# A change to a kernel

A Trainium2 kernel in raw Bass. Each change is traced through the code before it is run; then its result is given, and at the end why.

## The inputs

From the reference program:

~~~python
kernel_name = 'mk_gnn_preln_d4_gnn_r8_d6eeb2'
~~~

The reference program's inputs, by name, type and shape:

~~~text
x: float32 [1250, 512]
src: int32 [21250]
dst: int32 [21250]
edge_attr_128: float32 [21250, 128]
edge_weight: float32 [21250]
edge_weight1: float32 [21250, 1]
L0_gnn_W_self: float32 [512, 512]
L0_gnn_W_neigh: float32 [512, 512]
L0_gnn_bias: float32 [512]
L0_gnn_gamma: float32 [512]
L0_gnn_beta: float32 [512]
L1_gnn_W1: float32 [512, 256]
L1_gnn_b1: float32 [256]
L1_gnn_W2: float32 [256, 512]
L1_gnn_b2: float32 [512]
L2_gnn_W1: float32 [512, 640]
L2_gnn_b1: float32 [512]
L2_gnn_W2: float32 [512, 512]
L2_gnn_b2: float32 [512]
L2_gnn_W_ih: float32 [1536, 512]
L2_gnn_W_hh: float32 [1536, 512]
L2_gnn_b_ih: float32 [1536]
L2_gnn_b_hh: float32 [1536]
L2_gnn_gamma: float32 [512]
L2_gnn_beta: float32 [512]
L2_gnn_run_mean: float32 [512]
L2_gnn_run_var: float32 [512]
L3_gnn_W: float32 [512, 512]
L3_gnn_b: float32 [512]
~~~

## The kernel

This version passes the check below. Parts that the changes do not touch are left out, as marked.

~~~python
from contextlib import ExitStack
import numpy as np
import concourse.bass as bass
from concourse import mybir
F32 = mybir.dt.float32
I32 = mybir.dt.int32
F32R = mybir.dt.float32r
BF16 = mybir.dt.bfloat16
ALU = mybir.AluOpType
ACT = mybir.ActivationFunctionType
AX_X = mybir.AxisListType.X
P = 128
N = 1250
E = 21250
D = 512
DH = 256
DE = 128
NT = -(-N // P)
KT = D // P
LAST = N - (NT - 1) * P
# ... lines 21 to 25 left out
CELLS = NT * NT
# ... lines 27 to 30 left out
AW = CELLS * P
SPARE = 2
SPAN = 512 // (CELLS + 1)
SPANS = -(-J // SPAN)
EW = DE + 4
LN_EPS = 1e-5
# ... lines 37 to 54 left out
def build_gnn(nc, x_in, src_in, dst_in, attr_in, w_in, w1_in, w_self, w_neigh, b0, gamma0, beta0,
# ... lines 56 to 70 left out
    adj3_dram = nc.dram_tensor("adj3", (P, AW), F32, kind="Internal").ap()
    w1e_dram = nc.dram_tensor("wt_w1e", (P, D), F32, kind="Internal").ap()
    with ExitStack() as ctx:
# ... lines 74 to 92 left out
        agg_low = sb_behind(2 * AW - 8 * D, "agg_low", [P, 2, KT, P], F32R)
        spare_high = sb_behind(over_rows, "spare_high", [P, 9, D], F32R)
        arena = sb("arena", [P, 2 * AW + 3 * NT * D])
        adj = arena[:, 0:2 * AW]
        matrices = arena[:, 0:3 * AW].rearrange("p (m f) -> p m f", m=3)
        nodes = arena[:, 2 * AW:].rearrange("p (a t d) -> p a t d", a=3, t=NT)
        xs = nodes[:, 0]
        h = nodes[:, 1]
        g = arena[:, 2 * AW + 2 * NT * D:]
        ws_high = sb_under("ws_high", [P, 2, KT, D], F32R)
        ws = sb("ws", [P, 2, KT, D])
# ... lines 104 to 115 left out
        stats = sb("stats", [P, 6])
        mv = sb("mv", [P, NT, 2])
        rstd = sb("rstd", [P, NT])
        one_mv = sb("one_mv", [P, 2])
        one_rstd = sb("one_rstd", [P, 1])
# ... lines 121 to 131 left out
        adj3 = adj.rearrange("p (m c d) -> p m c d", m=2, c=CELLS)
        wst = g[:, 0:2 * KT * 640].rearrange("p (b k f) -> p b k f", b=2, k=KT)
        B1 = CELLS + 1
        B2 = NT + 1
# ... lines 136 to 140 left out
        def sort_part(words, dt=F32):
            a = adj[:, scur[0]:scur[0] + words]
# ... lines 143 to 153 left out
        oh = sort_part(B2 * J // 2, BF16).rearrange("p (b j) -> p b j", b=B2)
        cs = sort_part(B2 * J // 2, BF16).rearrange("p (b j) -> p b j", b=B2)
        sel = sort_part(B2 * J)
        assert scur[0] <= 2 * AW
        xf = xs.rearrange("p t d -> p (t d)")
# ... lines 159 to 177 left out
        ptot = temp(B2)
        pcum = temp(B2)
        before = temp(B1)
# ... lines 181 to 190 left out
        assert GROUP * P + GROUP // 2 * 3 * P <= arena.shape[1] - 3 * AW
        spare = arena[:, 3 * AW:]
# ... lines 193 to 201 left out
        b2_wide = hf[:, 2 * KT * D:2 * KT * D + D].rearrange("p (k f) -> p k f", k=KT)
        c_out = hf[:, 2 * KT * D + D:2 * KT * D + 2 * D]
        b2_col = vec[:, 0, 0:KT]
        early = adj[:, 0:6 * D].rearrange("p (b f) -> p b f", b=6)
        he, ye = early[:, 0:4], early[:, 4:6]
# ... lines 207 to 215 left out
        w2_sb = ws[:, 1].rearrange("p k f -> p (k f)")[:, KT * DH:KT * DH + 2 * D].rearrange("p (k f) -> p k f", k=2)
        r2 = g.rearrange("p (t f) -> p t f", t=NT)
        gru_w = adj[:, low.shape[1]:low.shape[1] + 6 * KT * D].rearrange("p (b k f) -> p b k f", b=6, k=KT)
        gru_end = low.shape[1] + 6 * KT * D
        acur = [gru_end]
        def adj_part(words):
            a = adj[:, acur[0]:acur[0] + words]
# ... lines 223 to 226 left out
        erow_far = ws[:, 1].rearrange("p k f -> p (k f)")[:, 0:GROUP * EW].rearrange("p (c f) -> p c f", c=GROUP)
# ... lines 228 to 239 left out
        acur[0] = 2 * AW - 8 * D
# ... lines 241 to 245 left out
        adj_part3 = adj[:, at3:at3 + 2 * NT * P].rearrange("p (b s d) -> p b s d", b=2, s=NT)
# ... lines 247 to 277 left out
        totals_ready = sem("totals_ready")
        order_ready = [sem(f"order_ready{k}") for k in range(2)]
        sorted_all = sem("sorted_all")
        vec_folded = sem("vec_folded")
        x1_ready = sem("x1_ready")
        square_ready, root_ready = sem("square_ready"), sem("root_ready")
        sums_clear = sem("sums_clear")
        for_act, act_read = sem("for_act"), sem("act_read")
# ... lines 286 to 293 left out
        x_free = sem("x_free")
# ... lines 295 to 301 left out
        b2_loaded, b2_ready = sem("b2_loaded"), sem("b2_ready")
        xe_loaded = [sem(f"xe_loaded{k}") for k in range(NT)]
        he_ready = sem("he_ready")
# ... lines 305 to 319 left out
        turned, turned_read = sem("turned"), sem("turned_read")
        hot_distance = sem("hot_distance")
        edge_mm, msg_added, high_ready, msg_ready = sem("edge_mm"), sem("msg_added"), sem("high_ready"), sem("msg_ready")
        hot_ready, summed, sums_added = sem("hot_ready"), sem("summed"), sem("sums_added")
        gru_loaded = sem("gru_loaded")
        weight_high, weight_low = sem("weight_high"), sem("weight_low")
        p_high, p_low = sem("p_high"), sem("p_low")
        w3_high, w3_low, agg_low_ready = sem("w3_high"), sem("w3_low"), sem("agg_low_ready")
        part_turned, part_high, part_low = sem("part_turned"), sem("part_high"), sem("part_low")
        b1_loaded = sem("b1_loaded")
        w1e_loaded = sem("w1e_loaded")
        vec2_loaded = sem("vec2_loaded")
        gate_in, gate_out = sem("gate_in"), sem("gate_out")
        x_done = sem("x_done")
# ... lines 334 to 348 stand in the diff
        for t in range(NT):
            h1_jobs += ([("h1T", t + 1)] if t + 1 < NT else []) + [("g1", t)]
        act_jobs += h1_jobs + [("a1T", t) for t in range(NT)]
        act_jobs += [("h2T", t) for t in range(NT)]
        act_jobs += [("agg3T", t) for t in range(NT)]
        A = numbered(act_jobs)
        dve_jobs = ["before", "total"] + [("slot", n) for n in range(len(SUMMED) - 1)] + ["prefix2", "tables"] + [("ys", t) for t in range(NT)]
        def sums_then(a, y):
            order = [(a, 0), (a, 1)]
            for t in range(NT):
                order += ([(a, t + 2)] if t + 2 < NT else []) + [(y, t)]
            return order
        dve_jobs += [("y0", t) for t in range(NT)]
        dve_jobs += [("x1", t) for t in range(NT)] + sums_then("a1", "y1")
# ... lines 363 to 367 left out
        root_jobs = [("he", t) for t in range(NT)]
# ... lines 369 to 371 left out
        ROOT = numbered(root_jobs)
# ... lines 373 to 375 left out
        wj = {b: A[("w", b, KT - 1 if b else 4)] + 1 for b in range(len(blocks))}
        raw_src = {"w1h": w1_2, "ih0": w_ih, "ih1": w_ih, "ih2": w_ih, "hh0": w_hh, "hh1": w_hh,
                   "hh2": w_hh, "w3": w_3, "self": w_self, "neigh": w_neigh}
# ... lines 379 to 387 left out
        def store_weights(sp, n):
            sp.wait_ge(act_read, wj[n])
            if n == 0:
                sp.dma_start(w1e_dram, tiles[:, 0]).then_inc(wt_stored[0], 16)
            sp.dma_start(wt_dram[blocks[n][0]], ws[:, n % 2].rearrange("p k f -> p (k f)")).then_inc(wt_stored[n % 2], 16)
        @block.sync
        def _(sp):
            def column(dst, src1d, done):
                sp.dma_start(dst[:, 0:JV], src1d[0:JV * P].rearrange("(p j) -> p j", j=JV)).then_inc(done, 16)
                sp.dma_start(dst[0:REST, JV:JV + 1], src1d[JV * P:E].rearrange("(p j) -> p j", j=1)).then_inc(done, 16)
            sp.wait_ge(const_ready, 1)
            column(srci, src_in, ends_loaded)
            column(dsti, dst_in, ends_loaded)
            column(wt_t, w_in, edges_loaded)
            column(w1t_t, w1_in.rearrange("e a -> (e a)"), edges_loaded)
            sp.wait_ge(zero_ready, 1)
            zc = (CELL_CHUNKS + SPARE) * 4
            sp.dma_start(cell_rows.rearrange("(p c) w -> p (c w)", p=P), h.rearrange("p t d -> p (t d)")[:, 0:zc]).then_inc(cells_zeroed, 16)
            for k in range(KT):
                sp.dma_start(b2_col[:, k:k + 1], b2_2[k * P:(k + 1) * P].rearrange("(p a) -> p a", a=1)).then_inc(b2_loaded, 16)
            zd = (DST_CHUNKS + SPARE) * EW
            part = zd // 6
            dz = dst_rows.rearrange("(p c) w -> p (c w)", p=P)
# ... lines 411 to 416 stand in the diff
                raw = raw_src[name]
                sp.dma_start(wst[:, n % 2, :, 0:wide],
                             raw[third * D:(third + 1) * D, :].rearrange("(o p) f -> p o f", p=P)).then_inc(raw_loaded[n % 2], 16)
                if n == 3:
                    sp.wait_ge(zeroed, 16 * 6)
                    sp.dma_start(w2_raw, w2_2.rearrange("(o p) f -> p o f", p=P)).then_inc(w2_loaded, 16)
                if 1 <= n <= len(stored_blocks):
                    store_weights(sp, n - 1)
                if n == len(blocks) - 1:
# ... lines 426 to 436 stand in the diff
                    sp.dma_start(wt_dram[f"m{gate}"], m_out.rearrange("p k f -> p (k f)")).then_inc(m_stored, 16)
                    sp.dma_start(c_dram[gate], c_out).then_inc(m_stored, 16)
            for t in range(1, NT + 2):
                if t <= NT:
                    sp.wait_ge(act_read, A[("zs", t - 1)] + 1)
                    sp.dma_start(z_dram[:, (t - 1) * D:t * D], he[:, (t - 1) % 4]).then_inc(he_stored[(t - 1) % 4], 16)
                if t >= 2:
                    sp.wait_ge(dve_read, V[("ys", t - 2)] + 1)
                    sp.dma_start(ys_dram[:, (t - 2) * D:(t - 1) * D], ye[:, t % 2]).then_inc(ye_stored[t % 2], 16)
            sp.wait_ge(c_scattered[0], 16 * SPAN * (SPANS // 2))
            sp.wait_ge(c_scattered[1], 16 * (J - SPAN * (SPANS // 2)))
            sp.dma_start(free[:, 0:CELL_CHUNKS * 4],
                         cell_rows.rearrange("(p c) w -> p (c w)", p=P)[:, 0:CELL_CHUNKS * 4]).then_inc(cells_loaded, 16)
            edge_v = attr_in[0:JV * P, :].rearrange("(p j) f -> p j f", j=JV)
# ... lines 451 to 455 left out
            sp.dma_start(ws[:].rearrange("p b k f -> p (b k f)"), z_dram[:, 0:2 * KT * D]).then_inc(z_loaded[0], 16)
# ... lines 457 to 474 left out
            edges3 = [0, NT * D, (NT + 2 * KT) * D, 2 * NT * D, AW]
# ... lines 476 to 487 left out
            for t in range(NT - 1):
                sp.dma_start(xs[:, t], x_in[t * P:(t + 1) * P, :]).then_inc(xe_loaded[t], 16)
            edge_turn(EARLY, False)
            sp.wait_ge(x_free, 2)
            sp.dma_start(xs[0:LAST, NT - 1], x_in[(NT - 1) * P:N, :]).then_inc(xe_loaded[NT - 1], 16)
# ... lines 493 to 499 left out
            sp.dma_start(b1_v, b1_2.rearrange("(a f) -> a f", a=1).to_broadcast([P, D])).then_inc(b1_loaded, 16)
            for v, row in ((bx_v, b_ih[0:D]), (by_v, b_ih[D:2 * D]), (bz_v, b_ih[2 * D:3 * D]),
                           (bw_v, b_hh[2 * D:3 * D]), (sc_v, gamma2), (sh_v, beta2)):
                sp.dma_start(v, row.rearrange("(a f) -> a f", a=1).to_broadcast([P, D])).then_inc(vec2_loaded, 16)
            sp.dma_start(mean_v, mean2.rearrange("(a f) -> a f", a=1).to_broadcast([P, D])).then_inc(vec2_loaded, 16)
# ... lines 505 to 508 left out
            sp.dma_start(var_v, var2.rearrange("(a f) -> a f", a=1).to_broadcast([P, D])).then_inc(vec2_loaded, 16)
            sp.dma_start(vec[:, 0], b_hh[0:D].rearrange("(a f) -> a f", a=1).to_broadcast([P, D])).then_inc(vec2_loaded, 16)
            sp.dma_start(vec[:, 1], b_hh[D:2 * D].rearrange("(a f) -> a f", a=1).to_broadcast([P, D])).then_inc(vec2_loaded, 16)
# ... lines 512 to 542 left out
            sp.dma_start(vec[:, 2], b_3.rearrange("(a f) -> a f", a=1).to_broadcast([P, D])).then_inc(vec_loaded, 16)
# ... lines 544 to 549 left out
            sp.dma_start(ws[:, 0].rearrange("p k f -> p (k f)"), wt_dram["w3"]).then_inc(w3_loaded, 16)
# ... lines 551 to 553 left out
            for t in range(NT):
                n = P if t + 1 < NT else LAST
                sp.wait_ge(x_done, t + 1)
                sp.dma_start(out[t * P:t * P + n, :], xs[0:n, t]).then_inc(stored, 16)
            sp.wait_ge(stored, 16 * NT)
        @block.gpsimd
        def _(pool):
# ... lines 561 to 637 left out
            def weights_turn(i, with_column=None, chunks=TURN):
                for q in range(chunks // 2):
                    pool.wait_ge(dst_hot, TURN // 2 * i + q + 1)
                    hot = ohd(2 * q, 2)
                    nc.gpsimd.tensor_tensor(hot[:, :, 1:3], hot[:, :, 0:1].to_broadcast([P, 2, 2, P]),
                                            cellm[:, bass.ds(TURN * i + 2 * q, 2), 2:4].unsqueeze(3).to_broadcast([P, 2, 2, P]),
                                            ALU.mult).then_inc(weighted, 1)
# ... lines 645 to 688 left out
        def _(act):
            def copy_job(job, dst, src=None):
                act.wait_ge(for_act, A[job] + 1)
                b = act_bank(job)
                nc.scalar.copy(dst, b[:, 0:src] if src else b[:]).then_inc(act_read, 1)
            def root(job, ap):
                act.wait_ge(square_ready, ROOT[job] + 1)
                nc.scalar.activation(ap, ap, ACT.Sqrt).then_inc(root_ready, 1)
            act.wait_ge(edges_loaded, 16 * 4)
            nc.scalar.copy(pay1[:, :, 2], wt_t)
            nc.scalar.copy(pay1[:, :, 3], w1t_t).then_inc(weights_copied, 1)
            for n in range(len(blocks)):
                m = n - 2
                if 0 <= m < len(stored_blocks):
# ... lines 703 to 717 stand in the diff
                        copy_job(("m", gate, k), m_out[:, k])
                    copy_job(("c", gate), c_out)
            def flat(t4):
                return t4.rearrange("p k n -> p (k n)")
            def one_hot_sources():
                def turn(i, chunks=TURN):
                    for q in range(chunks // 2):
                        at_least(act, block_done, TURN * i + 2 * q - 6)
                        for k in (2 * q, 2 * q + 1):
                            ins = nc.scalar.activation(ohs[:, k], iota1[:], ACT.Abs,
                                                       bias=cellm[:, bass.ds(TURN * i + k, 1), 0:1].rearrange("p a w -> p (a w)"))
                        ins.then_inc(src_distance, 1)
                        act.wait_ge(src_distance, TURN // 2 * i + q + 1)
                        two = ohs[:, 2 * q:2 * q + 2].rearrange("p c s -> p (c s)")
# ... lines 732 to 737 left out
            for t in range(NT):
# ... lines 739 to 741 left out
                if t + 2 < NT:
                    root(("he", t + 2), one_rstd[:])
                if t:
                    copy_job(("zs", t - 1), he[:, (t - 1) % 4])
            copy_job(("zs", NT - 1), he[:, (NT - 1) % 4])
            act.wait_ge(cells_loaded, 16)
            act.wait_ge(for_act, wj[len(blocks) - 1])
# ... lines 749 to 758 left out
            def g1_scaled(t):
# ... lines 760 to 762 left out
                nc.scalar.activation(g1[:, t], act_bank(("g1", t))[:, 0:DH], ACT.Copy,
                                     scale=dinv[:, t:t + 1]).then_inc(act_read, 1)
            for t in range(NT):
                if t == DINV_AFTER:
                    copy_job("deg1", deg[:, NT:2 * NT], NT)
                root(("y0", t), one_rstd[:])
# ... lines 769 to 777 left out
                root(("h1", t), rstd[:, t:t + 1])
# ... lines 779 to 783 left out
                nc.scalar.activation(h[:, t], xs[:, t], ACT.Relu, bias=mv[:, t, 0:1], scale=rstd[:, t:t + 1]).then_inc(h_ready, 1)
                if t == DINV_AFTER:
                    root("dinv", dinv[:])
# ... lines 787 to 790 left out
            nc.scalar.dma_start(ws[:, 0].rearrange("p k f -> p (k f)"), wt_dram["w1h"]).then_inc(p_loaded, 16)
            nc.scalar.dma_start(vec[:, 1], b2_1.rearrange("(a f) -> a f", a=1).to_broadcast([P, D])).then_inc(vec_loaded, 16)
# ... lines 793 to 796 left out
            nc.scalar.dma_start(vec[:, 0, 0:DH], b1_1.rearrange("(a f) -> a f", a=1).to_broadcast([P, DH])).then_inc(vec_loaded, 16)
# ... lines 798 to 802 left out
            for k in range(KT):
                nc.scalar.copy(w1h_high[:, k], ws[:, 0, k]).then_inc(p_high, 1)
# ... lines 805 to 808 left out
            for t in range(NT):
# ... lines 810 to 815 left out
                root(("n1", t), one_rstd[:])
                if t == NT - 1:
                    h2_turned(2)
                root(("h2", t), one_rstd[:])
            for t in range(3, NT):
                h2_turned(t)
                if t == BN_AFTER + 4:
                    root("bn", var_v)
# ... lines 824 to 877 left out
            for t in range(NT):
# ... lines 879 to 897 left out
                root(("h3", t), one_rstd[:])
# ... lines 899 to 905 left out
            for k in range(KT):
                nc.scalar.copy(ws_high[:, 1, k], ws[:, 0, k]).then_inc(w3_high, 1)
# ... lines 908 to 913 left out
        def _(pe):
            def to_act(job):
                at_least(pe, act_read, A[job] - 3)
# ... lines 917 to 920 left out
            def turn_tile(job, tile):
                b = to_act(job)
                k = tile.shape[-1] // P
                for q in range(k):
                    ins = nc.tensor.transpose(b[:, q * P:(q + 1) * P], tile[:, q * P:(q + 1) * P], ident[:])
                ins.then_inc(for_act, 1)
            def sort_products(job, cols):
                b = to_dve(job)
                nc.tensor.matmul(b[:, 0:cols], tri, ptot[:, 0:cols], start=True, stop=True)
                nc.tensor.matmul(b[:, 128:128 + cols], onesq, ptot[:, 0:cols], start=True, stop=True).then_inc(for_dve, 1)
            def linear(job, parts, wide):
# ... lines 932 to 934 left out
                for x, w in parts:
                    for k in range(x.shape[1]):
                        ins = nc.tensor.matmul(b[:, 0:wide], x[:, k], w[:, k], start=m == 0, stop=m == n - 1)
                        m += 1
                ins.then_inc(done, 1)
            def turn_weights(n):
                pe.wait_ge(raw_loaded[n % 2], 16 * (n // 2 + 1))
                for k in range(5 if n == 0 else KT):
                    b = to_act(("w", n, k))
                    f = (k * P) % 640
                    for o in range(KT):
                        ins = nc.tensor.transpose(b[:, o * P:(o + 1) * P], wst[:, n % 2, o, f:f + P], ident[:])
                    ins.then_inc(for_act, 1)
# ... lines 948 to 951 left out
            def count_span(g):
                n = columns(g) * B1
                for job, left in (("before", later[:, SPANS - 1 - g:SPANS - 1 - g + P]), ("total", ones_b)):
                    ins = nc.tensor.matmul(dve_bank(job)[:, 0:n], left, hot_span(g, columns(g)), start=g == 0, stop=g == SPANS - 1)
                    if g == SPANS - 1:
                        ins.then_inc(for_dve, 1)
            def rank_spans(n):
                b = to_dve(("slot", n))
                first, last = SUMMED[n], SUMMED[n + 1]
                pe.wait_ge(sums1_ready, n + 1)
                nc.tensor.matmul(b[:, 0:(last - first) * B1], below, sums1[:, first:last].rearrange("p g b -> p (g b)"),
                                 start=True, stop=False)
                for g in range(first, last):
                    ins = nc.tensor.matmul(b[:, (g - first) * B1:(g - first + 1) * B1], row_of[:, g], base_b,
                                           start=False, stop=g == last - 1)
                ins.then_inc(for_dve, 1)
            pe.wait_ge(sort_const, 1)
            for q in range(len(O_PARTS) - 1):
                pe.wait_ge(hot1_ready, q + 1)
                for g in range(O_PARTS[q], O_PARTS[q + 1]):
                    count_span(g)
            pe.wait_ge(const_ready, 8)
            pe.wait_ge(base_ready, 1)
            for n in range(len(blocks)):
                if n < 2:
                    rank_spans(n)
                elif n == 2:
                    rank_spans(2)
# ... lines 980 to 1004 stand in the diff
            nc.tensor.matmul(b[0:1, P:2 * P], tabf[:, 1:2], ident[:], start=True, stop=True)
            nc.tensor.matmul(b[0:1, 2 * P:3 * P], tabf[:, 2:3], ident[:], start=True, stop=True)
            nc.tensor.matmul(b[0:1, 3 * P:4 * P], tabf[:, 3:4], ident[:], start=True, stop=True).then_inc(for_dve, 1)
            def build_blocks():
                def turn(i, chunks=TURN):
                    for k in range(chunks):
                        at_least(pe, block_added, TURN * i + k - 3)
                        if k % 2 == 0:
                            pe.wait_ge(src_hot, TURN // 2 * i + k // 2 + 1)
                            pe.wait_ge(weighted, TURN // 2 * i + k // 2 + 1)
                        nc.tensor.matmul(pb[k % 4][:, 0:3 * P], ohs[:, k], ohd(k, 1).rearrange("p a m d -> p (a m d)"),
                                         start=True, stop=True).then_inc(block_done, 1)
                turn(0)
# ... lines 1018 to 1020 left out
            pe.wait_ge(he_ready, 1)
            turn_tile(("hsT", 0), he[:, 0])
            for t in range(NT):
                if t + 1 < NT:
                    pe.wait_ge(he_ready, t + 2)
                    turn_tile(("hsT", t + 1), he[:, (t + 1) % 4])
                pe.wait_ge(act_read, A[("hsT", t)] + 1)
                linear(("ys", t), [(hT[:, t % 2], ws[:, 1])], D)
                linear(("zs", t), [(hT[:, t % 2], ws[:, 0])], D)
# ... lines 1030 to 1032 left out
            def sum_neighbours(job, blocks_of, rows_of, wide):
                b = to_dve(job)
                for s in range(NT):
                    ins = nc.tensor.matmul(b[:, 0:wide], blocks_of[:, s], rows_of[:, s, 0:wide],
                                           start=s == 0, stop=s == NT - 1)
                ins.then_inc(for_dve, 1)
            def sum0(t, tiles_of):
                b = to_dve(("y0", t))
                for s in tiles_of:
                    ins = nc.tensor.matmul(b[:], matrix(0, t)[:, s], ws[:, s // KT, s % KT] if s < 2 * KT else h[:, s],
                                           start=s == 0, stop=s == NT - 1)
                if tiles_of[-1] == NT - 1:
                    ins.then_inc(for_dve, 1)
            def degrees(m):
                pe.wait_ge(deg_ready, m + 1)
                b = to_act(f"deg{m}")
                for t in range(NT):
                    ins = nc.tensor.matmul(b[:, t:t + 1], deg_parts[:, m, t], ones[:], start=True, stop=True)
                ins.then_inc(for_act, 1)
# ... lines 1052 to 1062 left out
            def linear_h1(t):
                if t == 0:
                    pe.wait_ge(w_loaded, 32)
                pe.wait_ge(act_read, A[("h1T", t)] + 1)
# ... lines 1067 to 1079 left out
            pe.wait_ge(act_read, A[("g1", NT - 1)] + 1)
# ... lines 1081 to 1090 left out
            for t in range(NT):
# ... lines 1092 to 1099 left out
                pe.wait_ge(act_read, A[("a1T", t)] + 1)
                linear(("y1", t), [(a1T[:, t % 2], w2_sb)], D)
            def linear_parts(job, left_high, left_low, right_high, right_low):
                b = to_dve(job)
                for k in range(KT):
                    nc.tensor.matmul(b[:], left_high[:, k], right_high[:, k], start=k == 0, stop=False)
                    nc.tensor.matmul(b[:], left_high[:, k], right_low[:, k], start=False, stop=False)
                    ins = nc.tensor.matmul(b[:], left_low[:, k], right_high[:, k], start=False, stop=k == KT - 1)
                ins.then_inc(for_dve, 1)
# ... lines 1109 to 1163 left out
            def turn_part(kind, t, tile):
# ... lines 1165 to 1167 left out
                for q in range(KT):
                    ins = nc.tensor.transpose(b[:, q * P:(q + 1) * P], tile[:, q * P:(q + 1) * P], ident[:])
                ins.then_inc(part_turned, 1)
# ... lines 1171 to 1175 left out
            def three_products(t, job, parts, b, first, last):
                bank = to_dve((job, t)) if first else dve_bank((job, t))
                for k in range(KT):
# ... lines 1179 to 1183 left out
                    ins = nc.tensor.matmul(bank[:], parts[1][:, k], high_w, start=False, stop=last and k == KT - 1)
                if last:
                    ins.then_inc(for_dve, 1)
# ... lines 1187 to 1198 left out
            def sum_rows3(t, rows_of, first, last):
                b = to_dve(("agg3", t)) if first else dve_bank(("agg3", t))
                pe.wait_ge(low3, PARTS3[("matrix", t)] + 1)
                for k in rows_of:
                    if t == 0:
                        pe.wait_ge(low3, PARTS3[("row", k)] + 1)
                    for left, right in ((0, 0), (0, 1), (1, 0)):
                        ins = nc.tensor.matmul(b[:], a3[:, t % 2, left, k], h3[:, right, k],
                                               start=first and k == rows_of[0] and left + right == 0,
                                               stop=last and k == rows_of[-1] and left == 1)
                if last:
                    ins.then_inc(for_dve, 1)
# ... lines 1211 to 1230 left out
        def _(dve):
            chain = [0]
            def link(ins):
                chain[0] += 1
                ins.then_inc(step, 1)
                dve.wait_ge(step, chain[0])
# ... lines 1237 to 1246 left out
            link(vts(row_p, pidx[:, 0:1], float(HALF), float(-HALF), ALU.is_ge, ALU.mult))
# ... lines 1248 to 1253 left out
            link(vstt(cell_b[:, 0:J], dt_f, float(NT), st_f, ALU.mult, ALU.add))
            dve.sem_inc(sort_const, 1)
            for q in range(len(O_PARTS) - 1):
                c = slice(SPAN * O_PARTS[q], min(SPAN * O_PARTS[q + 1], J))
                n = c.stop - c.start
                vtt(oh1[:, c], iob[:, 0:B1].unsqueeze(1).to_broadcast([P, n, B1]),
                    cell_b[:, c].unsqueeze(2).to_broadcast([P, n, B1]), ALU.is_equal).then_inc(hot1_ready, 1)
            vts(row_of, iob_f[:, 0:SPANS].unsqueeze(2).to_broadcast([P, SPANS, P]), row_p, None, ALU.is_equal)
# ... lines 1262 to 1266 left out
            vts(pay1[:, :, 0], st_f, 1.0, -1.0, ALU.add, ALU.mult)
# ... lines 1268 to 1271 left out
            nc.vector.tensor_reduce(before, whole(dve_bank("before")), AX_X, ALU.add).then_inc(dve_read, 1)
# ... lines 1273 to 1280 left out
            link(vtt(offs, endp, nsup, ALU.subtract))
            link(nc.vector.memset(offs[:, B1 - 1:B1], float(CELL_CHUNKS)))
            link(vstt(before, offs, float(P), before, ALU.mult, ALU.add))
# ... lines 1284 to 1299 left out
            def pick_spans(n):
# ... lines 1301 to 1303 left out
                for span in range(first, last):
                    k = min(SPAN, J - SPAN * span)
                    ins = vtt(picked[:, span % 2, 0:k],
                              b[:, (span - first) * B1:(span - first + 1) * B1].unsqueeze(1).to_broadcast([P, k, B1]),
                              oh1[:, SPAN * span:SPAN * span + k], ALU.mult)
                    if span < last - 1:
                        link(ins)
                    else:
                        ins.then_inc(dve_read, 1)
# ... lines 1313 to 1319 left out
                link(vtt(own5[:, :, d:], own5[:, :, d:], same5[:, :, d:], ALU.add))
            for n in range(len(BATCHES) - 1):
                c = slice(SPAN * BATCHES[n], min(SPAN * BATCHES[n + 1], J))
                for m in range(SUMMED.index(BATCHES[n]), SUMMED.index(BATCHES[n + 1])):
                    if 2 <= m < len(SUMMED) - 2:
                        sum_spans(m + 1)
                    pick_spans(m)
                link(vtt(t_i[:, c], sum_a[:, c], own[:, c], ALU.add))
                link(vts(t_j[:, c], t_i[:, c], 7, None, ALU.arith_shift_right))
                link(vts(t_i[:, c], t_i[:, c], P - 1, None, ALU.bitwise_and))
                link(nc.vector.tensor_copy(sum_a[:, c], t_i[:, c]))
                link(nc.vector.tensor_copy(sum_b[:, c], t_j[:, c]))
                link(vstt(sum_a[:, c], sum_a[:, c], float(CELL_CHUNKS + SPARE), sum_b[:, c], ALU.mult, ALU.add))
                nc.vector.tensor_copy(idx1[:, c], sum_a[:, c]).then_inc(order_ready[0], 1)
                if n == 0:
                    sum_spans(1)
                    sum_spans(2)
            for col in range(3):
                link(vts(cmp_t[:, 0:CELLS], endp[:, 0:CELLS], pidx[:, col:col + 1], None, ALU.is_le))
                link(nc.vector.tensor_reduce(tabf[:, col:col + 1], cmp_t[:, 0:CELLS], AX_X, ALU.add))
            link(vts(tabf[:, 0:3], tabf[:, 0:3], float(CELLS - 1), float(P), ALU.min, ALU.mult))
            dve.wait_ge(b2_loaded, 16 * KT)
            nc.vector.tensor_copy(b2_wide, b2_col.unsqueeze(2).to_broadcast([P, KT, P])).then_inc(b2_ready, 1)
            nc.vector.tensor_copy(pay2[:].bitcast(I32)[:, :, 0], srci)
            link(vts(pay2[:, :, 1], dt_f, 1.0, -1.0, ALU.add, ALU.mult))
            def places(buckets, bucket_of, chunks, unit, job, idx, tab_cols, width, ready):
                ohb, csb = oh[:, 0:buckets], cs[:, 0:buckets]
                link(vtt(ohb, iob[:, 0:buckets].unsqueeze(2).to_broadcast([P, buckets, J]),
                         bucket_of.unsqueeze(1).to_broadcast([P, buckets, J]), ALU.is_equal))
                flat_oh = ohb.rearrange("p b j -> p (b j)")
                flat_cs = csb.rearrange("p b j -> p (b j)")
                link(nc.vector.tensor_tensor_scan(flat_cs, flat_oh, flat_oh, 0.0, ALU.add, ALU.max))
                link(nc.vector.tensor_copy(pcum[:, 0:buckets], csb[:, :, J - 1]))
                nc.vector.tensor_copy(ptot[:, 0:1], pcum[:, 0:1])
                vtt(ptot[:, 1:buckets], pcum[:, 1:buckets], pcum[:, 0:buckets - 1],
                    ALU.subtract).then_inc(totals_ready, 1)
                b = dve_bank(job)
                dve.wait_ge(for_dve, V[job] + 1)
                link(vts(cnts[:, 0:buckets], b[:, 128:128 + buckets], float(unit - 1), None, ALU.add))
                link(nc.vector.tensor_copy(cnti[:, 0:buckets], cnts[:, 0:buckets]))
# ... lines 1360 to 1363 left out
                link(vtt(offs[:, 0:buckets], endp[:, 0:buckets], nsup[:, 0:buckets], ALU.subtract))
                link(vts(offs[:, 0:buckets], offs[:, 0:buckets], float(unit), None, ALU.mult))
                link(nc.vector.memset(offs[:, buckets - 1:buckets], float(chunks * P)))
                link(vtt(offs[:, 0:buckets], offs[:, 0:buckets], b[:, 0:buckets], ALU.add))
                link(vtt(offs[:, 0:buckets], offs[:, 0:buckets], pcum[:, 0:buckets], ALU.subtract))
                link(vtt(offs[:, 0:buckets], offs[:, 0:buckets], ptot[:, 0:buckets], ALU.add))
                ins = vts(offs[:, 0:buckets], offs[:, 0:buckets], -1.0, None, ALU.add)
                ins.then_inc(dve_read, 1)
                dve.wait_ge(dve_read, V[job] + 1)
                for lo in range(0, J, width):
                    c = slice(lo, lo + width)
                    part = sel[:, 0:buckets * width].rearrange("p (b j) -> p b j", b=buckets)
                    for q in range(buckets):
                        ins = vstt(part[:, q], csb[:, q, c], offs[:, q:q + 1], ohb[:, q, c], ALU.add, ALU.mult)
                    link(ins)
                    link(nc.vector.tensor_reduce(sum_a[:, c], part.rearrange("p b j -> p j b"), AX_X, ALU.add))
                    link(nc.vector.tensor_copy(t_i[:, c], sum_a[:, c]))
                    link(vts(t_j[:, c], t_i[:, c], 7, None, ALU.arith_shift_right))
                    link(vts(t_i[:, c], t_i[:, c], P - 1, None, ALU.bitwise_and))
                    link(nc.vector.tensor_copy(sum_a[:, c], t_i[:, c]))
                    link(nc.vector.tensor_copy(sum_b[:, c], t_j[:, c]))
                    link(vstt(sum_a[:, c], sum_a[:, c], float(chunks + SPARE), sum_b[:, c], ALU.mult, ALU.add))
                    nc.vector.tensor_copy(idx[:, c], sum_a[:, c]).then_inc(ready, 1)
                for n, col in enumerate(tab_cols):
                    link(vts(cmp_t[:, 0:buckets - 1], endp[:, 0:buckets - 1], pidx[:, n:n + 1], None, ALU.is_le))
                    link(nc.vector.tensor_reduce(tabf[:, col:col + 1], cmp_t[:, 0:buckets - 1], AX_X, ALU.add))
# ... lines 1390 to 1396 stand in the diff
                link(nc.vector.reciprocal(ap, ap))
            def layernorm(job, dst, src):
                link(nc.vector.bn_stats(stats[:], src))
                link(nc.vector.bn_aggr(one_mv[:], stats[:]))
                inverse_root(job, one_rstd[:], vts(one_rstd[:], one_mv[:, 1:2], LN_EPS, None, ALU.add))
                link(vts(dst, src, one_mv[:, 0:1], one_rstd[:], ALU.subtract, ALU.mult))
            def read(job, emit):
                dve.wait_ge(for_dve, V[job] + 1)
                emit(dve_bank(job)).then_inc(dve_read, 1)
                dve.wait_ge(dve_read, V[job] + 1)
            def norm0(t):
                if t >= 4:
                    dve.wait_ge(he_stored[t % 4], 16 * (t // 4))
                    dve.wait_ge(for_act, A[("hsT", t - 4)] + 1)
# ... lines 1411 to 1417 stand in the diff
            four = free[0:1, 0:WORDS * PACK].rearrange("p (w k) -> p w k", k=PACK)
            top = free[0:1, D:D + WORDS]
            top_i = free[0:1, D + WORDS:D + 2 * WORDS].bitcast(I32)
            link(nc.vector.tensor_copy(free[0:1, 0:WORDS * PACK], b[0:1, 0:WORDS * PACK]))
            vts(top, four[:, :, 3], float(1 << 2 * FIELD), None, ALU.mult)
            link(vstt(four[:, :, 1], four[:, :, 2], float(1 << FIELD), four[:, :, 1], ALU.mult, ALU.add))
            link(vstt(four[:, :, 1], four[:, :, 0], 1.0 / (1 << FIELD), four[:, :, 1], ALU.mult, ALU.add))
            nc.vector.tensor_copy(top_i, top)
            link(nc.vector.tensor_copy(cells_at, four[:, :, 1]))
            link(vtt(cells_at, cells_at, top_i, ALU.bitwise_or))
            nc.vector.tensor_copy(dst_at, b[0:1, 3 * P:3 * P + DST_PAIRS]).then_inc(dve_read, 1)
            dve.wait_ge(dve_read, V["tables"] + 1)
            dve.wait_ge(vec_loaded, 48)
            for k in range(2):
                dve.wait_ge(wt_stored[k], 16 * (4 - 2 * k))
            for t in range(NT):
                if t + 2 < NT:
                    norm0(t + 2)
# ... lines 1436 to 1442 left out
                nc.vector.memset(xs[:, t], 0.0)
# ... lines 1444 to 1451 left out
            link(nc.vector.memset(adj[:, 0:6 * D], 0.0))
            def hot(i, k):
                vtt(ohd(k % TURN, 2)[:, :, 0], counting.unsqueeze(1).to_broadcast([P, 2, P]),
                    cellm[:, bass.ds(PLACED * i + k, 2), 1:2].to_broadcast([P, 2, P]), ALU.is_equal).then_inc(dst_hot, 1)
# ... lines 1456 to 1495 left out
            def degree(m, group):
                for s in range(1, NT):
                    for n, part in enumerate(group):
# ... lines 1499 to 1503 left out
                        ins = vtt(total, blocks_of[:, :, 0] if s == 1 else total, blocks_of[:, :, s], ALU.add)
                        ins.then_inc(step, 1)
# ... lines 1506 to 1510 left out
            nc.vector.memset(xs[:, NT - 1], 0.0).then_inc(x_free, 1)
            degree(1, halves)
            dve.sem_inc(deg_ready, 1)
            dve.wait_ge(act_read, A["deg0"] + 1)
            link(vts(invc[:], deg[:, 0:NT], 1.0, None, ALU.max))
            link(nc.vector.reciprocal(invc[:], invc[:]))
            for t in range(NT):
# ... lines 1518 to 1521 left out
                read(("y0", t), lambda b: vstt(y, b[:], invc[:, t:t + 1], y, ALU.mult, ALU.add))
                link(nc.vector.bn_stats(stats[:], y))
                link(nc.vector.bn_aggr(one_mv[:], stats[:]))
                inverse_root(("y0", t), one_rstd[:], vts(one_rstd[:], one_mv[:, 1:2], LN_EPS, None, ALU.add))
                link(vstt(y, y, one_mv[:, 0:1], vec[:, 1], ALU.subtract, ALU.mult))
                dve.wait_ge(xe_loaded[t], 32)
                link(vtt(xs[:, t], xs[:, t], vec[:, 2], ALU.add))
                chain[0] += 1
                vstt(xs[:, t], y, one_rstd[:], xs[:, t], ALU.mult, ALU.add).then_inc(step, 1)
                dve.wait_ge(step, chain[0])
                dve.sem_inc(y_used, 1)
                link(nc.vector.bn_stats(stats[:], xs[:, t]))
                link(nc.vector.bn_aggr(mv[:, t], stats[:]))
                inverse_root(("h1", t), rstd[:, t:t + 1], vts(rstd[:, t:t + 1], mv[:, t, 1:2], LN_EPS, None, ALU.add))
                vts(mv[:, t, 0:1], mv[:, t, 0:1], rstd[:, t:t + 1], -1.0, ALU.mult, ALU.mult).then_inc(norm_ready, 1)
                if t == DINV_AFTER:
                    dve.wait_ge(act_read, A["deg1"] + 1)
# ... lines 1539 to 1541 left out
                    link(vtt(dinv[:], dinv[:], dmask[:], ALU.mult))
                    dve.sem_inc(dinv_ready, 1)
            dve.wait_ge(vec_loaded, 80)
            for t in range(NT):
                x = x1[:, t]
                read(("x1", t), lambda b: vtt(x, b[:, 0:DH], g1[:, t], ALU.add))
                link(vstt(x, x, dinv[:, t:t + 1], vec[:, 0, 0:DH], ALU.mult, ALU.add))
                vts(x, x, 0.0, dinv[:, t:t + 1], ALU.max, ALU.mult).then_inc(x1_ready, 1)
# ... lines 1550 to 1554 left out
            for k in range(KT):
                dve.wait_ge(p_high, k + 1)
                vtt(w1h_low[:, k], ws[:, 0, k], w1h_high[:, k].bitcast(F32), ALU.subtract).then_inc(p_low, 1)
            def low_h2(t):
                dve.wait_ge(act_read, A[("h2T", t)] + 1)
                vtt(h2T_low[:, t % 2], act_bank(("h2T", t))[:].rearrange("p (k n) -> p k n", k=KT),
                    h2T_high[:, t % 2].bitcast(F32), ALU.subtract).then_inc(p_low, 1)
            sum1(0)
            sum1(1)
            for t in range(NT):
# ... lines 1565 to 1570 left out
                read(("y1", t), lambda b: vstt(y, b[:], dinv[:, t:t + 1], vec[:, 1], ALU.mult, ALU.add))
                link(nc.vector.tensor_tensor_reduce(h[:, t], y, y, 1.0, 0.0, ALU.mult, ALU.add, one_rstd[:]))
                inverse_root(("n1", t), one_rstd[:], vts(one_rstd[:], one_rstd[:], 1e-24, None, ALU.max))
                link(vstt(xs[:, t], y, one_rstd[:], xs[:, t], ALU.mult, ALU.add))
                if t == NT - 1:
                    low_h2(2)
                layernorm(("h2", t), h[:, t], xs[:, t])
                vts(h[:, t], h[:, t], 0.0, None, ALU.max).then_inc(h_ready, 1)
            dve.wait_ge(b1_loaded, 16)
            for t in range(NT):
# ... lines 1581 to 1585 left out
                if t == BN_AFTER:
                    dve.wait_ge(vec2_loaded, 16 * 13)
                    vts(var_v, var_v, BN_EPS, None, ALU.add).then_inc(square_ready, 1)
# ... lines 1589 to 1591 left out
            dve.wait_ge(root_ready, ROOT["bn"] + 1)
            link(nc.vector.reciprocal(var_v, var_v))
            link(vtt(sc_v, sc_v, var_v, ALU.mult))
            link(vtt(mean_v, mean_v, sc_v, ALU.mult))
            link(vtt(sh_v, sh_v, mean_v, ALU.subtract))
# ... lines 1597 to 1604 left out
            def low(i, k):
# ... lines 1606 to 1608 left out
                vstt(low_part[:, k % 4], rows[:, k % GROUP], 0.0, high[:, k % 4].bitcast(F32), ALU.max, ALU.subtract).then_inc(msg_ready, 1)
# ... lines 1610 to 1635 left out
            def low_of_turned(kind, t):
                n = 0 if kind == "hgT" else 1
                dve.wait_ge(part_high, 2 * t + n + 1)
                vtt(high[:, 2 * n + 1], part_bank(kind, t)[:], high[:, 2 * n].bitcast(F32), ALU.subtract).then_inc(part_low, 1)
            def low_of_weights(b):
                for k in range(KT):
                    dve.wait_ge(weight_high, KT * b + k + 1)
                    vtt(gru_low[b][:, k], gru_w[:, b, k], gru_high[b][k].bitcast(F32), ALU.subtract).then_inc(weight_low, 1)
# ... lines 1644 to 1648 left out
            def low_matrix(t):
                dve.wait_ge(high3, PARTS3[("matrix", t)] + 1)
                vtt(a3[:, t % 2, 1], adj_part3[:, t % 2], a3[:, t % 2, 0].bitcast(F32), ALU.subtract).then_inc(low3, 1)
            def low_rows(k):
                dve.wait_ge(high3, PARTS3[("row", k)] + 1)
                vtt(h3[:, 1, k], h[:, k], h3[:, 0, k].bitcast(F32), ALU.subtract).then_inc(low3, 1)
            for t in range(NT):
                r, z, n, m = (gates[:, k] for k in range(4))
                count = deg[:, t:t + 1]
                rest = xs[:, t]
                def without_gates():
                    link(vtt(m, h[:, t], one_more, ALU.mult))
                    link(vtt(rest, rest, m, ALU.add))
                    link(vtt(rest, rest, sh_v, ALU.add))
                    link(vstt(m, cn_v, count, bz_v, ALU.mult, ALU.add))
# ... lines 1664 to 1668 left out
                for gate, name, c_v, b_v in ((r, "r", cr_v, bx_v), (z, "z", cz_v, by_v)):
                    read((name, t), lambda b: vstt(gate, c_v, count, b[:], ALU.mult, ALU.add))
                    vtt(gate, gate, b_v, ALU.add).then_inc(gate_in, 1)
# ... lines 1672 to 1674 left out
                link(vtt(n, n, r, ALU.mult))
                dve.wait_ge(gate_out, 3 * t + 2)
                link(vtt(z, z, sc_v, ALU.mult))
# ... lines 1678 to 1686 left out
                link(vtt(n, n, h[:, t], ALU.subtract))
                link(vtt(n, n, z, ALU.mult))
# ... lines 1689 to 1693 left out
                layernorm(("h3", t), h[:, t], xs[:, t])
# ... lines 1695 to 1701 left out
            def low_agg(t):
                dve.wait_ge(act_read, A[("agg3T", t)] + 1)
                vtt(agg_low[:, t % 2], act_bank(("agg3T", t))[:].rearrange("p (k n) -> p k n", k=KT),
                    hT_high[:, t % 2].bitcast(F32), ALU.subtract).then_inc(agg_low_ready, 1)
            sum3(0)
            low_matrix(2)
            for k in range(KT):
                dve.wait_ge(w3_high, k + 1)
                vtt(ws_high[:, 0, k], ws[:, 0, k], ws_high[:, 1, k].bitcast(F32), ALU.subtract).then_inc(w3_low, 1)
            low_agg(0)
            sum3(1)
            for t in range(NT):
# ... lines 1714 to 1719 left out
                read(("y3", t), lambda b: vtt(xs[:, t], b[:], xs[:, t], ALU.add))
                vtt(xs[:, t], xs[:, t], vec[:, 2], ALU.add).then_inc(x_done, 1)
# ... lines 1722 to 1740 left out
~~~

## The check

Each version is built for the chip and then run in the instruction-level simulator with its race detector on. The run must end, and the outputs must be finite and agree with the reference within bounds. A version can fail by a data race, a semaphore race, a deadlock, NaN or inf, wrong values, a read of memory that it has not written, or a refusal by the build. The simulator fills memory that was never written with NaN and refuses most reads of bytes that still belong to an earlier tile. The race detector takes semaphore waits and drains, with what follows from them, as order. Queue order serves between TensorE's matmuls and transposes, except in the row-tile case below; on another engine it does not order a compute instruction's write after an earlier compute instruction's read, whatever the distance. It also counts as data races, when nothing orders them, two engines on one PSUM bank and 32-partition quadrant, reads included; two matmuls from different row tiles of one tiling mode into one bank and quadrant; and two Pool instructions in which different Q7 cores both read or both write the same 16 partitions, the cores being counted from each operand's start partition. A wait on an engine's compute instruction covers its earlier compute instructions. Most reads of SBUF or PSUM bytes last written under another tensor's name are refused, padding included.

## Change 1, to the kernel above

~~~diff
--- before.py
+++ after.py
@@ -334,15 +334,16 @@
         stored = sem("stored")
         blocks = [("w1h", 0), ("hh0", 0), ("hh1", 1), ("hh2", 2), ("w3", 0), ("ih0", 0), ("ih1", 1), ("ih2", 2),
                   ("neigh", 0), ("self", 0)]
-        PREFIX2_AFTER = 5
+        PREFIX2_AFTER = 7
+        X_AFTER = 8
         DINV_AFTER = 1
         BN_AFTER = 4
         BEHIND = 3
         act_jobs = []
         for n, (name, third) in enumerate(blocks):
             act_jobs += [("w", n, k) for k in range(5 if n == 0 else KT)]
-            if name[0:2] == "ih":
-                act_jobs += [("m", third, k) for k in range(KT)] + [("c", third)]
+            if blocks[n - 1][0][0:2] == "ih":
+                act_jobs += [("m", blocks[n - 1][1], k) for k in range(KT)] + [("c", blocks[n - 1][1])]
         for t in range(NT + 1):
             act_jobs += ([("hsT", t)] if t < NT else []) + ([("zs", t - 1)] if t else [])
         h1_jobs = ["deg0", "deg1", ("h1T", 0)]
@@ -411,6 +412,12 @@
             for k in range(6):
                 sp.dma_start(dz[:, k * part:(k + 1) * part], h.rearrange("p t d -> p (t d)")[:, 0:part]).then_inc(zeroed, 16)
             for n, (name, third) in enumerate(blocks):
+                if n == X_AFTER:
+                    sp.wait_ge(sorted_all, 1)
+                    sp.wait_ge(x_free, 1)
+                    for t in range(NT):
+                        m = P if t + 1 < NT else LAST
+                        sp.dma_start(xs[0:m, t], x_in[t * P:t * P + m, :]).then_inc(xe_loaded[t], 16)
                 if n >= 2:
                     sp.wait_ge(for_act, wj[n - 2])
                 wide = DE + D if name == "w1h" else D
@@ -426,11 +433,6 @@
                     sp.wait_ge(b2_ready, 1)
                     for k, v in enumerate((b0, gamma0, beta0)):
                         sp.dma_start(vec[:, k], v.rearrange("(a f) -> a f", a=1).to_broadcast([P, D])).then_inc(vec_loaded, 16)
-                    sp.wait_ge(sorted_all, 1)
-                    sp.wait_ge(x_free, 1)
-                    for t in range(NT):
-                        m = P if t + 1 < NT else LAST
-                        sp.dma_start(xs[0:m, t], x_in[t * P:t * P + m, :]).then_inc(xe_loaded[t], 16)
                 if blocks[n - 2][0][0:2] == "ih":
                     gate = blocks[n - 2][1]
                     sp.wait_ge(act_read, A[("c", gate)] + 1)
@@ -703,15 +705,16 @@
                     act.wait_ge(wt_stored[m % 2], 16 * (m // 2 + 1) + (16 if m % 2 == 0 else 0))
                 elif m >= 0:
                     act.wait_ge(for_act, A[("c", blocks[m][1])] + 1)
-                if blocks[n][0] == "neigh":
-                    root(("he", 0), one_rstd[:])
+                if blocks[n][0] == "self":
                     root(("he", 1), one_rstd[:])
                 for k in range(KT):
                     copy_job(("w", n, k), ws[:, n % 2, k])
                 if n == 0:
                     copy_job(("w", 0, 4), tiles[:, 0])
-                if blocks[n][0][0:2] == "ih":
-                    gate = blocks[n][1]
+                if blocks[n][0] == "neigh":
+                    root(("he", 0), one_rstd[:])
+                if blocks[n - 1][0][0:2] == "ih":
+                    gate = blocks[n - 1][1]
                     if gate:
                         act.wait_ge(m_stored, 32 * gate)
                     for k in range(KT):
@@ -980,25 +983,26 @@
                     rank_spans(3)
                 elif n < 5:
                     rank_spans(n + 1)
-                elif n == 5:
+                turn_weights(n)
+                if n == 6:
                     rank_spans(6)
-                    rank_spans(7)
-                turn_weights(n)
-                if n == PREFIX2_AFTER:
-                    pe.wait_ge(totals_ready, 1)
-                    sort_products("prefix2", B2)
-                if blocks[n][0][0:2] == "ih":
-                    gate = blocks[n][1]
+                if blocks[n - 1][0][0:2] == "ih":
+                    gate = blocks[n - 1][1]
                     pe.wait_ge(w2_loaded, 16)
                     pe.wait_ge(b2_ready, 1)
-                    pe.wait_ge(act_read, wj[n])
+                    pe.wait_ge(act_read, wj[n - 1])
                     for k in range(KT + 1):
                         job = ("m", gate, k) if k < KT else ("c", gate)
                         b = to_act(job)
                         for o in range(KT):
                             left = w2_raw[:, o, k * P:(k + 1) * P] if k < KT else b2_wide[:, o]
-                            ins = nc.tensor.matmul(b[:], left, ws[:, n % 2, o], start=o == 0, stop=o == KT - 1)
+                            ins = nc.tensor.matmul(b[:], left, ws[:, (n - 1) % 2, o], start=o == 0, stop=o == KT - 1)
                         ins.then_inc(for_act, 1)
+                if n == 6:
+                    rank_spans(7)
+                if n == PREFIX2_AFTER:
+                    pe.wait_ge(totals_ready, 1)
+                    sort_products("prefix2", B2)
             pe.wait_ge(sorted_all, 1)
             b = to_dve("tables")
             nc.tensor.matmul(b[0:1, 0:P], tabf[:, 0:1], ident[:], start=True, stop=True)
@@ -1390,7 +1394,8 @@
             places(B2, dt_b, DST_CHUNKS, PAIR, "prefix2", idx2, [3], J, order_ready[1])
             vts(tabf[:, 3:4], tabf[:, 3:4], float(NT - 1), float(D), ALU.min, ALU.mult).then_inc(sorted_all, 1)
             nc.vector.memset(xs[:, NT - 1], 0.0).then_inc(x_free, 1)
-            nc.vector.memset(adj[:, 6 * D:], 0.0)
+            half = (6 * D + 2 * AW) // 2
+            nc.vector.memset(adj[:, 6 * D:half], 0.0)
             def inverse_root(job, ap, square):
                 square.then_inc(square_ready, 1)
                 dve.wait_ge(root_ready, ROOT[job] + 1)
@@ -1411,7 +1416,15 @@
                 dve.wait_ge(xe_loaded[t], 16)
                 layernorm(("he", t), he[:, t % 4], xs[:, t])
                 vts(he[:, t % 4], he[:, t % 4], 0.0, None, ALU.max).then_inc(he_ready, 1)
-            norm0(0)
+            dve.wait_ge(xe_loaded[0], 16)
+            link(nc.vector.bn_stats(stats[:], xs[:, 0]))
+            link(nc.vector.bn_aggr(one_mv[:], stats[:]))
+            vts(one_rstd[:], one_mv[:, 1:2], LN_EPS, None, ALU.add).then_inc(square_ready, 1)
+            nc.vector.memset(adj[:, half:], 0.0)
+            dve.wait_ge(root_ready, ROOT[("he", 0)] + 1)
+            link(nc.vector.reciprocal(one_rstd[:], one_rstd[:]))
+            link(vts(he[:, 0], xs[:, 0], one_mv[:, 0:1], one_rstd[:], ALU.subtract, ALU.mult))
+            vts(he[:, 0], he[:, 0], 0.0, None, ALU.max).then_inc(he_ready, 1)
             norm0(1)
             b = dve_bank("tables")
             dve.wait_ge(for_dve, V["tables"] + 1)
~~~

### Trace

1. The hunks, in order.
 - Constants and ACT job list: `PREFIX2_AFTER` goes 5 to 7, `X_AFTER = 8` is new, and the `("m", ...)`/`("c", ...)` jobs of an "ih" block move behind the weight jobs of the next block.
 - SP: the loads of `xs` (waits on `sorted_all`, `x_free`; increments of `xe_loaded[t]`) move from the last weight trip to the head of trip n = 8.
 - ACT: `root(("he", 0))` moves behind the copies of "neigh", `root(("he", 1))` to the head of "self", and the m/c copies shift one trip.
 - PE: `rank_spans(6)` and `rank_spans(7)` leave trip 5 for trip 6, one before and one after the gate products. Those products read `ws[:, (n - 1) % 2]`. `prefix2` moves to the end of trip 7.
 - DVE: the `adj` memset is split at `half`.
 - DVE: `norm0(0)` is written out, with the second memset between its square and its root.

2. Block indices: 0 w1h, 1 hh0, 2 hh1, 3 hh2, 4 w3, 5 ih0, 6 ih1, 7 ih2, 8 neigh, 9 self. `blocks[n - 1]` at n = 0 is `blocks[-1]` = "self", which does not start with "ih", so no stray job appears. The gates then fall at n = 6, 7, 8. The new ACT order is w6, m0 (four jobs), c0, w7, m1, c1, w8, m2, c2, w9. PE issues `turn_weights(n)` and then the gate products; ACT copies in the same order. The numbering agrees on both sides.

3. Is `ws` overwritten before a gate reads it? Gate 0 at n = 6 reads `ws[:, 1]`, written by ACT on trip 5 and covered by `pe.wait_ge(act_read, wj[n - 1])`. ACT next writes slot 1 on trip 7, with m = 5, behind `act.wait_ge(for_act, A[("c", blocks[m][1])] + 1)`, which is c0. Trip 8 writes slot 0 behind c1, and trip 9 writes slot 1 behind c2. Each overwrite waits for the last reader. This closes.

4. SP and `m_out`: on trip 7 SP waits for `A[("c", 0)] + 1`, which ACT supplies at the end of its trip 6, and stores. ACT on trip 7 waits for `m_stored` at 32 before copying gate 1. SP has already issued raw load 7 before that c0 wait. On trips 8 and 9 the pattern repeats with 64. No cycle appears there by itself.

5. SP at n = 8 waits for `sorted_all`. That increment follows `places(B2, ...)` on DVE, which needs `prefix2`, issued by PE at the end of trip 7. PE trip 7 needs raw load 7, already issued, and ACT's trip 7, which needs `m_stored` at 32 from SP's trip 7. So this wait is satisfiable provided PE reaches the end of trip 7.

6. Does PE reach that point? PE trip 6 now runs:
 - `turn_weights(6)`
 - `rank_spans(6)`
 - the gate branch, since `blocks[5]` is "ih0", with `pe.wait_ge(w2_loaded, 16)` and `pe.wait_ge(b2_ready, 1)`
 - the products
 - only then `if n == 6: rank_spans(7)`

 The `b2_ready` wait therefore stands in front of `rank_spans(7)` in PE's stream. Before the change, trip 5 ran both `rank_spans(6)` and `rank_spans(7)` ahead of the gate.

7. Who increments `b2_ready`? The only printed increment is on DVE: `nc.vector.tensor_copy(b2_wide, ...).then_inc(b2_ready, 1)`. It stands after the whole loop `for n in range(len(BATCHES) - 1)` and the three-column table loop. That loop calls `pick_spans(m)` for each m from `SUMMED.index(BATCHES[n])` to `SUMMED.index(BATCHES[n + 1])`. SP's trip 9 only waits on `b2_ready`.

8. How many slots are there? `rank_spans(7)` reads `SUMMED[7]` and `SUMMED[8]` and looks up the job `("slot", 7)`, so `SUMMED` has at least 9 entries. PE issues slots 0 and 1 on trips 0 and 1, slots 2 and 3 on trip 2, 4 on trip 3, 5 on trip 4, then 6 and 7. So there are eight slots, and slot 7 is the last. J is about 167 (E / P = 166.02), SPAN = 512 // 101 = 5, SPANS = 34, so slot 7 holds the last spans.

9. Could DVE pick slot 7 after `b2_ready` instead? The definitions of `BATCHES` and `SUMMED` are left out. The only printed call of `pick_spans` is in that loop, and `idx1[:, c]` is written only there for every column, with the end clipped by `min(..., J)`. From `b2_ready` to `sorted_all` the printed DVE code picks no slot, and the one gap there lies inside `places` between the `cnts` steps and the `offs` steps. Slot 7 must therefore be picked ahead of the `b2_wide` copy.

10. Does the pick wait for PE? The first lines of `pick_spans` (1301 to 1303) are left out, but it reads `b[:, (span - first) * B1:...]`, the PSUM result that `rank_spans` announces with `ins.then_inc(for_dve, 1)`. Every other reader of a `dve_bank` waits for `for_dve` at `V[job] + 1`. For slot 7 that value includes the increment of `rank_spans(7)`. Were there no wait, the earlier version would have raced.

11. The cycle: PE on trip 6 waits for `b2_ready` before it issues `rank_spans(7)`. DVE waits for slot 7's `for_dve` inside the last batch, in front of the copy that increments `b2_ready`. The Trainium skill says engines have their own instruction streams and synchronize only through semaphores; neither stream can step past its wait. No other engine supplies either increment: SP's b2 loads bring only `b2_loaded`. The hang is met on every schedule.

12. The remaining places. On ACT trip 8, `root(("he", 0), ...)` comes after the w8 copies and needs `square_ready` at 1. That needs `xe_loaded[0]`, loaded by SP ahead of raw load 8. SP's wait for `sorted_all` there does not depend on trip 8 of PE. No second cycle shows.

13. The memset split: the two parts, `6 * D:half` and `half:`, cover the same columns as before. The second is followed on DVE by the root wait. The written-out norm uses `link` between dependent steps, and its square is ordered to ACT by `square_ready`. `he[:, 0]` is at `adj[:, 0:D]`, outside both memsets. This closes.

14. Weighing: the numbering, the `ws` slots and the moved x loads hold. The move of `rank_spans(7)` behind the `b2_ready` wait puts PE and DVE in a circular wait on trip 6, independent of timing. The unseen contents of `BATCHES` and the head of `pick_spans` leave little room. The forecast is a deadlock before any output is stored.

Verdict before the run: it deadlocks (chance of passing: 4 in 100).

### Result

The version deadlocked.

~~~text
DeadlockException: Deadlock detected!
simulate(): machine quiescent with 22 timeline(s) still parked — deadlock:
  core 0 I-101: parked on SemWait { wait: SyncWait { sync_type: semaphore, id: 129, ant_name: Some("act_read"), wait_mode: sem_ge_imm, wait_value: Some(34), wait_reg: None }, receive_overhead_ns: 0 }
  core 0 I-1878: parked on SemWait { wait: SyncWait { sync_type: semaphore, id: 128, ant_name: Some("for_act"), wait_mode: sem_ge_imm, wait_value: Some(30), wait_reg: None }, receive_overhead_ns: 8 }
  core 0 I-3385: parked on SemWait { wait: SyncWait { sync_type: semaphore, id: 161, ant_name: Some("b2_ready"), wait_mode: sem_ge_imm, wait_value: Some(1), wait_reg: None }, receive_overhead_ns: 12 }
  core 0 I-6819: parked on SemWait { wait: SyncWait { sync_type: semaphore, id: 130, ant_name: Some("for_dve"), wait_mode: sem_ge_imm, wait_value: Some(10), wait_reg: None }, receive_overhead_ns: 7 }
[cut]
~~~

## Trying a fix

Step 11 found this cycle: the waits for `b2_ready` 1 and `for_dve` 10 (slot 7) are its two halves; `for_act` 30 (gate 0) and `act_read` 34 (`c0`) follow. The listing is cut. `rank_spans(7)` must be issued ahead of the `b2_ready` wait.

~~~diff
--- before.py
+++ after.py
@@ -987,4 +987,5 @@
                 if n == 6:
                     rank_spans(6)
+                    rank_spans(7)
                 if blocks[n - 1][0][0:2] == "ih":
                     gate = blocks[n - 1][1]
@@ -999,6 +1000,4 @@
                             ins = nc.tensor.matmul(b[:], left, ws[:, (n - 1) % 2, o], start=o == 0, stop=o == KT - 1)
                         ins.then_inc(for_act, 1)
-                if n == 6:
-                    rank_spans(7)
                 if n == PREFIX2_AFTER:
                     pe.wait_ge(totals_ready, 1)
~~~

With slot 7 issued before the gate, DVE can pick it and reach the `b2_wide` copy, which releases PE. Slots 6 and 7 keep their order, as in the passing version, so the job numbers hold. `prefix2` on trip 7 then supplies `sorted_all` for SP's trip 8. The remaining risk is a race in the earlier x loads or the split memset, over left-out buffer places; the printed waits appear to cover both. Chance of passing: 86 in 100.

The patched version passed the check.

The run confirms that the patch cures the fault; the patched version was not run on a chip. It gives up part of the change: gate 0's products no longer stand between slots 6 and 7. The rest of the change stays, though no run tested its hunks singly. "must be issued ahead" is too strong: the `b2_wide` copy could instead stand on DVE before the pick of slot 7, which would break this cycle too. Whether that copy's buffer is free that early rests on left-out lines.

## Why change 1 failed

A wait can be met only if its increment does not itself depend on work that the waiting engine issues later. The rule comes from the code, and the Trainium skill's hang page lists unsatisfiable semaphore waits as a cause of hangs. Before the change, both rank calls preceded trip 5's gate, which kept this order safe. A chip would hang as well (not run).

The trace in hindsight. Steps 6, 7 and 11 decided it, and the message confirms them.

Step 10 goes beyond the printed lines: "Every other reader of a `dve_bank` waits for `for_dve`". The reduce of `dve_bank("before")` is printed with no wait beside it, since the lines before it are left out.

Steps 9 and 10 rested on left-out lines, the contents of `BATCHES` and the head of `pick_spans`. The count in DVE's wait settles both: it waits there for slot 7, ahead of the copy.

The recounted figures hold: eight slots, SPAN 5, SPANS 34. Step 12's finding of no second cycle agrees with the pass of the patched version. Step 4 is loose at its end: ACT's wait for `m_stored` at 64 falls on trip 8, and trip 9 has only SP's store of gate 2, with no such wait on ACT.

To carry over. When a producer call comes to stand behind a wait in one engine's stream, find the increment of that wait and check whether it depends, directly or through other engines, on what that call produces.
